# A change to a kernel

A Trainium2 kernel in raw Bass. Each change is traced through the code before it is run; then its result is given, and at the end why.

## The inputs

From the reference program:

~~~python
kernel_name = 'mk_decoder_postln_d1_seqx_r8_c2f9c2'
~~~

The reference program's inputs, by name, type and shape:

~~~text
x: float32 [4, 256, 128]
ctx_1024: float32 [4, 512, 128]
mask_1x1xSxS2_bk1: bool [1, 1, 256, 512]
L0_attn_Q: float32 [16, 64, 128]
L0_attn_K: float32 [16, 64, 128]
L0_attn_V: float32 [16, 64, 128]
L0_attn_O: float32 [128, 1024]
L0_xattn_Wq: float32 [128, 128]
L0_xattn_bq: float32 [128]
L0_xattn_Wk: float32 [128, 128]
L0_xattn_bk: float32 [128]
L0_xattn_Wv: float32 [128, 128]
L0_xattn_bv: float32 [128]
L0_xattn_Wo: float32 [128, 128]
L0_xattn_bo: float32 [128]
L0_ffn_norm_weight: float32 [128]
L0_ffn_gate_w: float32 [8, 128]
L0_ffn_w1: float32 [8, 256, 128]
L0_ffn_b1: float32 [8, 256]
L0_ffn_w2: float32 [8, 128, 256]
L0_ffn_b2: float32 [8, 128]
~~~

## The kernel

This version passes the check below. Parts that the changes do not touch are left out, as marked.

~~~python
from contextlib import ExitStack
import concourse.bass as bass
from concourse import mybir
F32 = mybir.dt.float32
BF16 = mybir.dt.bfloat16
U8 = mybir.dt.uint8
U32 = mybir.dt.uint32
I32 = mybir.dt.int32
ALU = mybir.AluOpType
ACT = mybir.ActivationFunctionType
AX = mybir.AxisListType
B, S, D = 4, 256, 128
SK = 512
H, DH = 16, 64
XH, XD = 16, 8
E, F = 8, 256
P = 128
QT = S // P
KT = SK // P
TILES = B * QT
# ... lines 21 to 25 left out
LN_EPS = 1e-5
# ... lines 27 to 51 left out
class Plan:
    def __init__(self, tiles):
        self.tiles, self.n, self.t0 = tiles, len(tiles), tiles[0]
# ... lines 55 to 57 left out
        self.k0, self.width = tiles[0] * P, self.n * P
# ... lines 59 to 64 left out
def build(nc, x, ctx_in, mask, aQ, aK, aV, aO, Wq, bq, Wk, bk, Wv, bv, Wo, bo, norm_w, gate_w,
          w1, b1, w2, b2, c_ident, c_causal, c_rope, c_fill, c_iota, out):
    with ExitStack() as top:
        def sb(name, shape, dt=F32, scope=top):
            return scope.enter_context(nc.sbuf_tensor(name, shape, dt))
        def sem(name):
            return top.enter_context(nc.semaphore(name))
        x_n = sb("x_n", [P, TILES, D])
# ... lines 73 to 75 left out
        b2_n = sb("b2_n", [E, D])
        neghalf = sb("neghalf", [P, TILES])
        iota = sb("iota", [P, E])
        big = sb("big", [P, 2 * H * D])
        ps = [top.enter_context(nc.psum_tensor(f"ps{i}", [P, 512], F32)) for i in range(2)]
        ps2 = [top.enter_context(nc.psum_tensor(f"pd{i}", [P, 1024], F32)) for i in range(2)]
# ... lines 82 to 89 left out
        with ExitStack() as att:
            identb = sb("identb", [P, P], BF16, att)
            early_open = sb("early_open", [1, 1], I32, att)
            xw_T = sb("xw_T", [P, 4, D], scope=att)
            xws_T = sb("xws_T", [P, 2, D], scope=att)
            cols_s = sb("cols_s", [P, 2], scope=att)
            bv_bc = sb("bv_bc", [P, D], scope=att)
            bo_bc = sb("bo_bc", [P, D], scope=att)
# ... lines 98 to 101 left out
            x1b = sb("x1b", [P, TILES, D], scope=att)
            x1c = sb("x1c", [P, QT, D], scope=att)
            x1_T = sb("x1_T", [P, S], scope=att)
            z_T = sb("z_T", [P, 8, S], scope=att)
            o_T = sb("o_T", [P, 8, D], scope=att)
            rot = sb("rot", [P, 2, SK], scope=att)
            q_parts = sb("q_parts", [P, PARTS, S], BF16, att)
            res = sb("res", [P, QT, D], scope=att)
            stats = sb("stats", [P, QT, 6], scope=att)
            mv = sb("mv", [P, QT, 2], scope=att)
            rstd = sb("rstd", [P, QT], scope=att)
# ... lines 113 to 117 left out
def out_proj(nc, bank, z_T, o_T, q):
    for j in range(8):
        last = nc.tensor.matmul(bank[:, q * D:(q + 1) * D], z_T[:, j, q * P:(q + 1) * P], o_T[:, j, :],
                                start=(j == 0), stop=(j == 7))
    return last
def moments(nc, ch, res, stats, mv, ready, passed):
    for q in range(QT):
        ch.link(nc.vector.bn_stats(stats[:, q, :], res[:, q, :]), passed=passed)
        last = nc.vector.bn_aggr(mv[:, q, :], stats[:, q, :])
    last.then_inc(ready, 1)
def normalise(nc, res, mv, rstd, dst, ready):
    for q in range(QT):
        last = nc.vector.tensor_scalar(dst[:, q, :], res[:, q, :], mv[:, q, 0:1], rstd[:, q:q + 1],
                                       ALU.subtract, ALU.mult)
    last.then_inc(ready, 1)
def both(row):
    return row.rearrange("p (a d) -> p a d", a=1).broadcast_to((P, QT, D))
# ... lines 135 to 139 left out
def q_round(eng, g, b, value, stored, loaded):
    q_parts, q_parts_d, q_op = g["q_parts"], g["q_parts_d"], g["q_op"]
    eng.dma_start(q_parts_d[b].rearrange("h d a k -> (h d) (a k)"),
                  q_parts[:, :, :].rearrange("p a k -> p (a k)")).then_inc(stored, 16)
    eng.wait_ge(stored, value)
# ... lines 145 to 148 left out
def row_scores_unit(nc, pe, g, plan, b, i, done):
    ps, q_op, k_op, identb, maskb = (g[k] for k in ("ps", "q_op", "k_op", "identb", "maskb"))
    h0, q = i // QT * plan.heads, i % QT
    for hh in range(plan.heads):
        dst = ps[i % 2][:, hh * plan.width:(hh + 1) * plan.width]
        ks = slice(plan.k0, plan.k0 + plan.width)
        nc.tensor.matmul(dst, identb[:, :], maskb[:, q, ks], start=True, stop=False)
        last = nc.tensor.matmul(dst, q_op[0:SROWS, h0 + hh, b * S + q * P:b * S + (q + 1) * P],
                                k_op[0:SROWS, b, h0 + hh, ks], start=False, stop=True)
# ... lines 158 to 163 left out
def self_block(nc, g):
# ... lines 165 to 169 left out
    (x_n, x1b, x1c, x1_T, ident, identb, xw_T, xws_T, cols, cols_s, bv_bc, bo_bc, b2_n, rope, maskb, mask_T, v_aug,
     neghalf, iota, ps, ps2, psx, k_parts_d, q_parts_d, k_op, q_op, z_T, o_T, rot, q_parts, big, ops_loaded, res,
     stats, mv, rstd) = (
        g[k] for k in ("x_n", "x1b", "x1c", "x1_T", "ident", "identb", "xw_T", "xws_T", "cols", "cols_s", "bv_bc",
                       "bo_bc", "b2_n", "rope", "maskb", "mask_T", "v_aug", "neghalf", "iota", "ps", "ps2", "psx",
                       "k_parts_d", "q_parts_d", "k_op", "q_op", "z_T", "o_T", "rot", "q_parts", "big",
                       "ops_loaded", "res", "stats", "mv", "rstd"))
    early_open, row_scores, row_max = g["early_open"], g["row_scores"], g["row_max"]
    with ExitStack() as st:
        def sb(name, shape, dt=F32):
            return st.enter_context(nc.sbuf_tensor(name, shape, dt))
        def sem(name):
            return g["top"].enter_context(nc.semaphore(name))
        qk_T = big[:, 0:H * D].rearrange("p (h d) -> p h d", h=H)
        v_n = big[:, H * D:2 * H * D].rearrange("p (t f) -> p t f", t=QT)
# ... lines 185 to 194 left out
        ctx_n = sb("ctx_n", [P, KT, D])
        ctx_T = sb("ctx_T", [P, SK])
        k_parts = sb("k_parts", [P, PARTS, SK], BF16)
        rows = sb("rows", [27, D])
        rows_s = sb("rows_s", [2, D])
# ... lines 200 to 205 left out
        xw_raw = prob_T[:, 0:4, 0:D]
# ... lines 207 to 222 left out
        dve_chain = sem("dve_chain"); dve_ln = sem("dve_ln"); dve_q = sem("dve_q"); pool_chain = sem("pool_chain")
# ... lines 224 to 278 left out
        psS = [ps2[0][:, 0:512], ps2[0][:, 512:1024], ps2[1][:, 0:512], ps2[1][:, 512:1024]]
# ... lines 280 to 284 left out
        def _(sp):
            half = lambda w, n: w[n * H // 2:(n + 1) * H // 2].rearrange("(j two) h m -> (two h) j m", two=2)
            xv = x.rearrange("b (t p) m -> p (b t) m", p=P)
            for n in range(2):
                sp.dma_start(q_raw[:, 4 * n:4 * n + 4, :], half(aQ, n)).then_inc(ld_qk[n], 16)
# ... lines 290 to 294 left out
            for n, w in enumerate((Wq, Wk, Wv, Wo)):
# ... lines 296 to 301 left out
            sp.dma_start(bv_bc[:, :], one(bv).broadcast_to((P, D))).then_inc(ld_bc, 16)
            sp.dma_start(bo_bc[:, :], one(bo).broadcast_to((P, D))).then_inc(ld_bc, 16)
            sp.dma_start(iota[:, :], c_iota.broadcast_to((P, E))).then_inc(ld_bc, 16)
# ... lines 305 to 309 left out
            def body(pl, plan):
# ... lines 311 to 313 left out
                ks = slice(plan.k0, plan.k0 + plan.width)
# ... lines 315 to 330 left out
            def program(plan):
                body(Place(0, True, False), plan)
                with sp.Fori(0, B - 2) as i:
# ... lines 334 to 337 left out
        def _(pool):
            pool.memset(neghalf[:, :], -0.5).then_inc(consts_ready, 1)
            pool.memset(v_aug[:, :, :, :, XD:XD + 1], 1.0).then_inc(consts_ready, 1)
            def body(pl):
                b = pl.b
                for h in range(H):
                    s = h % 4
                    pool.wait_ge(rinv_ready, b * H + h + 1)
                    nc.gpsimd.tensor_tensor(prob[:, s, 0:P], prob[:, s, 0:P],
                                            rinv[:, s, 0:1].broadcast_to((P, P)), ALU.mult)
                    nc.gpsimd.tensor_tensor(prob[:, s, P:3 * P], prob[:, s, P:3 * P],
                                            rinv[:, s, 1:2].broadcast_to((P, S)), ALU.mult).then_inc(prob_ready, 1)
                    if h == 8 and not pl.first:
                        ch = Steps(pool, pool_chain, b - 1, 1)
                        wait_alone(pool, passed, var_ready, b)
                        ch.link(nc.gpsimd.tensor_scalar(rstd[:, :], mv[:, :, 1], LN_EPS, None, ALU.add))
                        nc.gpsimd.tensor_tensor(rstd[:, :], rstd[:, :], neghalf[:, 0:QT],
                                                ALU.pow).then_inc(rstd_ready, 1)
                        ch.done()
            body(Place(0, True, False))
            with pool.Fori(0, B - 2) as i:
# ... lines 359 to 361 left out
        def _(act):
            half = lambda w, n: w[n * H // 2:(n + 1) * H // 2].rearrange("(j two) h m -> (two h) j m", two=2)
            for n in range(2):
                act.dma_start(k_raw[:, 4 * n:4 * n + 4, :], half(aK, n)).then_inc(ld_qk[n], 16)
            act.dma_start(ident[:, :], c_ident).then_inc(ld_id, 16)
            one = lambda v: v.rearrange("(a n) -> a n", a=1)
            for r0, n, v in ((0, 1, one(bq)), (1, 1, one(bk)), (2, 1, one(norm_w)), (3, E, gate_w),
                             (11, 2 * E, b1.rearrange("e (t p) -> (e t) p", p=P))):
# ... lines 370 to 427 left out
            def program(plan):
                for t in range(H):
                    step(Place(0, True, False), plan, t)
                with act.Fori(0, B - 2) as i:
# ... lines 432 to 437 left out
        def _(pe):
# ... lines 439 to 473 left out
            def item(pl, plan, name):
# ... lines 475 to 484 left out
                elif name == "ctx":
                    pe.wait_ge(ld_ctx, (b + 1) * 16)
                    for c, kt in enumerate(plan.tiles):
# ... lines 488 to 528 left out
                else:
                    pe.wait_ge(proj_act, pl.emptied("xt"))
                    for n, w in enumerate((xw_T[:, 0, :], xws_T[:, 0, :])):
                        last = nc.tensor.matmul(bank[:, n * S:(n + 1) * S], w, x1_T[:, :], start=True, stop=True)
                    last.then_inc(proj_ready, 1)
            def score_four(pl, h):
# ... lines 535 to 543 left out
                for g2 in range(2):
                    j = (h // 2 + g2) % 4
                    two = [(psS[2 * g2 + i], slice(DH * i, DH * (i + 1))) for i in range(2)]
# ... lines 547 to 562 left out
            def pv_four(pl, h):
# ... lines 564 to 570 left out
                for h2 in (h, h + 2):
                    pe.wait_ge(prob_T_copied, b * H + h2 + 2 + 2)
                    z = psZ[:, (h2 - h) * P:(h2 - h) * P + S]
                    two = [(h2 + i, slice(DH * i, DH * (i + 1))) for i in range(2)]
# ... lines 575 to 603 left out
            def program(plan):
                for t in range(H):
                    step(Place(0, True, False), plan, t)
                with pe.Fori(0, B - 2) as i:
# ... lines 608 to 613 left out
        def _(dve):
# ... lines 615 to 622 left out
            nc.vector.tensor_scalar(maskb[:, :, :], mask_raw[:, :, :], NEG_MASK, None, ALU.mult).then_inc(maskb_ready, 1)
# ... lines 624 to 646 left out
            def mask_scores(b, h):
# ... lines 648 to 650 left out
                nc.vector.tensor_tensor_reduce(prob[:, s, 0:P], psS[h % 4][:, 0:P], causal[:, P:2 * P], -1.0,
                                               3.0e38, ALU.add, ALU.min, nmax[:, s, 0:1])
                nc.vector.tensor_tensor_reduce(prob[:, s, P:3 * P], psS[h % 4][:, P:3 * P], causal[:, :], -1.0,
                                               3.0e38, ALU.add, ALU.min, nmax[:, s, 1:2]).then_inc(masked, 1)
# ... lines 655 to 658 left out
            def item(pl, plan, name, ch, chl, chq):
# ... lines 660 to 680 left out
                elif name in ("k0", "k1"):
# ... lines 682 to 688 left out
                    nc.vector.scalar_tensor_tensor(rot[:, n, 0:width], bank[:, 0:width], bias,
                                                   rope[:, n, plan.k0:plan.k0 + width], ALU.add,
                                                   ALU.mult).then_inc(proj_dve, 1)
                    if n == 1:
                        dve.wait_ge(proj_dve, pl.emptied("k1"))
                        r0, r1 = rot[:, 0, 0:width], rot[:, 1, 0:width]
                        ch.link(nc.vector.tensor_tensor(r0, r0, r1, ALU.add))
# ... lines 696 to 701 left out
                elif name == "cv":
                    heads = lambda v, t: v.rearrange("p (t h d) -> p t h d", t=t, h=XH)
                    nc.vector.tensor_tensor(v_aug[:, b, plan.t0:, :, 0:XD].rearrange("p t h d -> p t h d"),
                                            heads(bank[:, 0:width], plan.n),
                                            heads(bv_bc[:, :], 1).broadcast_to((P, plan.n, XH, XD)),
                                            ALU.add).then_inc(proj_dve, 1)
                elif name in ("o0", "o1"):
                    q = int(name[1])
                    nc.vector.tensor_tensor(res[:, q, :], bank[:, q * D:(q + 1) * D],
                                            x_n[:, bass.ds(2 * b - 2 + q, 1), :].rearrange("p a d -> p (a d)"),
                                            ALU.add).then_inc(proj_dve, 1)
                    if q == 1:
                        dve.wait_ge(proj_dve, pl.emptied("o1"))
                        moments(nc, chl, res, stats, mv, var_ready, passed)
                elif name == "q":
                    for n, bias in enumerate((cols, cols_s)):
                        last = nc.vector.scalar_tensor_tensor(rot[:, n, 0:S], bank[:, n * S:(n + 1) * S], bias[:, 0:1],
                                                              rope[:, n, 0:S], ALU.add, ALU.mult)
                    last.then_inc(proj_dve, 1)
            def body(pl, plan):
                b = pl.b
                ch = Steps(dve, dve_chain, b, 4)
                chl = Steps(dve, dve_ln, b - 1, 2)
                chq = Steps(dve, dve_q, b - 1, 4)
                for t in range(H + 4 if pl.last else H):
                    if t < H and t % 4 == 0:
                        mask_scores(b, t)
                    if t <= H and (t >= 1 or not pl.first):
                        invert(b, t - 1)
                    if t < H and t % 4 != 3:
                        mask_scores(b, t + 1)
                    if pl.last:
                        for rb, i in row_units(plan, t):
                            dve.wait_ge(row_scores, rb * plan.rows + i + 1)
                            row_max_unit(nc, g, plan, rb, i, row_max)
                    if t == 10 and not pl.first:
                        dve.wait_ge(rstd_ready, b)
                        normalise(nc, res, mv, rstd, x1c, x1_ready)
                        dve.wait_ge(x1_ready, b)
                        nc.vector.tensor_tensor(x1b[:, bass.ds(2 * b - 2, 2), :], x1c[:, :, :], both(bo_bc[:, :]),
                                                ALU.add)
                    if t == (13 if pl.last else 15) and not pl.first:
                        dve.wait_ge(proj_dve, pl.emptied("q"))
                        chq.link(nc.vector.tensor_tensor(rot[:, 0, 0:S], rot[:, 0, 0:S], rot[:, 1, 0:S], ALU.add))
                        dve.wait_ge(qparts_stored, (b - 1) * 16 + 1)
                        split_queries(nc, chq, rot, q_parts, qparts_ready)
                    if t == 15 and not pl.last:
                        dve.wait_ge(proj_ready, pl.made("v3"))
                        copy_xb(b + 1)
                    for name in pl.items(t):
                        if by(name) == "dve":
                            item(pl, plan, name, ch, chl, chq)
                ch.done()
                if not pl.first:
                    chl.done()
                    chq.done()
            take_y(0, 1, ps[0])
            take_y(1, 2, ps[1])
            copy_xb(0)
            take_y(2, 3, ps[0])
            take_y(3, 4, ps[1])
            def program(plan):
                body(Place(0, True, False), plan)
                with dve.Fori(0, B - 2) as i:
                    body(Place(i + 1, False, False), plan)
                body(Place(B - 1, False, True), plan)
            for_either(dve, early_open, program)
def mixture(nc, g, st, sem, c):
    passed = g["passed"]
    (x2_n, ident, cols, b2_n, neghalf, iota, ps, ps2, psx, out) = (
        g[k] for k in ("x2_n", "ident", "cols", "b2_n", "neghalf", "iota", "ps", "ps2", "psx", "out"))
    (t_n, t_T, w1_T, w2_T, w1_cur, old, t_copied, w_copied, w1c_ready, out_taken, z_copied, z_normed,
     x2c_copied) = (
        c[k] for k in ("t_n", "t_T", "w1_T", "w2_T", "w1_cur", "old", "t_copied", "w_copied", "w1c_ready",
                       "out_taken", "z_copied", "z_normed", "x2c_copied"))
    GATE_COL, B1_COL = 3, 11
    HALF = TOK // 2
    def sb(name, shape, dt=F32):
        return st.enter_context(nc.sbuf_tensor(name, shape, dt))
    logits = sb("logits", [P, TILES, E])
    top8 = sb("top8", [P, TILES, 8])
    idx8 = sb("idx8", [P, TILES, 8], U32)
    idx = sb("idx", [P, TILES, 2])
    gap = sb("gap", [P, TILES])
    tgap = sb("tgap", [P, TILES])
    wts = sb("wts", [P, 2, TILES])
    comb = sb("comb", [P, TILES, E])
    comb2 = sb("comb2", [P, TILES, E])
    hid = old[1].rearrange("p (s t n) -> p s t n", s=2, t=2)
    acc = old[2][:, 0:TILES * D].rearrange("p (t d) -> p t d", d=D)
    fin = old[2][:, TILES * D:2 * TILES * D].rearrange("p (t d) -> p t d", d=D)
    comb_T = old[3][0:E, 0:TOK]
    gate_T = old[3][0:E, TOK:2 * TOK]
    stats = sb("statsm", [P, TILES, 6])
    mv = sb("mvm", [P, TILES, 2])
    rstd = sb("rstdm", [P, TILES])
    gates = sem("gates"); gates_T = sem("gates_T"); gates_copied = sem("gates_copied"); gap_ready = sem("gap_ready")
    tgap_ready = sem("tgap_ready"); comb_ready = sem("comb_ready"); comb_turned = sem("comb_turned")
    comb_copied = sem("comb_copied"); bias_ready = sem("bias_ready")
    hid_ready = sem("hid_ready"); gelu_done = sem("gelu_done"); o_ready = sem("o_ready")
    o_added = sem("o_added"); varm_ready = sem("varm_ready"); rstdm_ready = sem("rstdm_ready")
    fin_ready = sem("fin_ready"); stored = sem("stored"); chain = sem("dvem_chain")
# ... lines 804 to 818 stand in the diff
            nc.gpsimd.tensor_copy(w1_cur[:, slot, :, :], w1_T[:, bass.ds(2 * e, 2), :]).then_inc(w1c_ready, 1)
# ... lines 820 to 831 stand in the diff
            nc.scalar.activation(w1_cur[:, e, :, :], w1_T[:, 2 * e:2 * e + 2, :], ACT.Copy).then_inc(w1c_ready, 1)
        act.sem_inc(gelu_done, 4)
        def take_gates(hf):
            act.wait_ge(gates_T, hf + 1)
            nc.scalar.activation(gate_T[:, hf * HALF:(hf + 1) * HALF], ps2[0][0:E, hf * HALF:(hf + 1) * HALF],
                                 ACT.Copy).then_inc(gates_copied, 1)
        def gelu(e, slot, units=range(4)):
            for u in units:
                hf, t = u // 2, u % 2
                act.wait_ge(o_ready, e * 2 + 2)
                wait_alone(act, passed, hid_ready, e * 4 + 8 + u + 1)
                nc.scalar.activation(hid[:, slot, t, hf * HALF:(hf + 1) * HALF], psH[u][:, :], ACT.Gelu,
                                     bias=cols[:, bass.ds(B1_COL + 2 * e + t, 1)]).then_inc(gelu_done, 1)
        for hf in range(2):
            take_gates(hf)
            gelu(0, 0, range(2 * hf, 2 * hf + 2))
        gelu(1, 1, range(2))
        act.wait_ge(gap_ready, 1)
        nc.scalar.activation(tgap[:, :], gap[:, :], ACT.Tanh, scale=0.5).then_inc(tgap_ready, 1)
        gelu(1, 1, range(2, 4))
        for hf in range(2):
            act.wait_ge(comb_turned, hf + 1)
            nc.scalar.activation(comb_T[:, hf * HALF:(hf + 1) * HALF], ps2[hf][0:E, 512:1024],
                                 ACT.Copy).then_inc(comb_copied, 1)
        with act.Fori(1, E // 2) as i:
            gelu(2 * i, 0)
            gelu(2 * i + 1, 1)
    def tensor(pe, turn_tokens):
        pe.sem_inc(hid_ready, 8)
        pe.sem_inc(o_ready, 4)
        def gates_of(hf):
            nc.tensor.matmul(ps2[0][0:E, hf * HALF:(hf + 1) * HALF], cols[:, GATE_COL:GATE_COL + E],
                             t_T[:, hf * HALF:(hf + 1) * HALF], start=True, stop=True).then_inc(gates_T, 1)
        def hidden(e, slot, units=range(4)):
            pe.wait_ge(w1c_ready, e + 1)
            for u in units:
                hf, t = u // 2, u % 2
                pe.wait_ge(gelu_done, e * 4 + u + 1)
                nc.tensor.matmul(psH[u][:, :], w1_cur[:, slot, t, :], t_T[:, hf * HALF:(hf + 1) * HALF],
                                 start=True, stop=True).then_inc(hid_ready, 1)
        def outputs(e, slot, rnd, halves=range(2)):
            pe.wait_ge(gelu_done, e * 4 + 4 + 4)
            for hf in halves:
                pe.wait_ge(o_added, rnd * 2 + hf + 1)
                for c in range(4):
                    for t in range(2):
                        last = nc.tensor.matmul(psO[hf][:, c * D:(c + 1) * D],
                                                hid[:, slot, t, (4 * hf + c) * P:(4 * hf + c + 1) * P],
                                                w2_T[:, bass.ds(2 * e + t, 1), :].rearrange("p a d -> p (a d)"),
                                                start=(t == 0), stop=(t == 1))
                last.then_inc(o_ready, 1)
        pe.wait_ge(w_copied, E)
        pe.wait_ge(t_copied, B - 1 + 1)
        pe.wait_ge(out_taken, B + 2)
        pe.wait_ge(z_copied, 4 * B + 1)
        pe.wait_ge(z_normed, 4 * B + 1)
        gates_of(0)
        hidden(0, 0, range(2))
        turn_tokens(B - 1, ps2[1][:, 512:1024])
        pe.wait_ge(t_copied, B + 1)
        gates_of(1)
        hidden(0, 0, range(2, 4))
        pe.wait_ge(gates_copied, 2)
        for t in range(TILES):
            last = nc.tensor.transpose(ps2[0][:, t * E:(t + 1) * E], gate_T[:, t * P:(t + 1) * P], ident[0:E, 0:E])
        last.then_inc(gates, 1)
        hidden(1, 1)
        outputs(0, 0, 0, range(1))
        pe.wait_ge(comb_ready, 1)
        for hf in range(2):
            for c in range(4):
                last = nc.tensor.transpose(ps2[hf][0:E, 512 + c * P:512 + (c + 1) * P], comb[:, 4 * hf + c, :],
                                           ident[:, :])
            last.then_inc(comb_turned, 1)
        outputs(0, 0, 0, range(1, 2))
        for hf in range(2):
            pe.wait_ge(comb_copied, hf + 1)
            pe.wait_ge(o_added, 2 + hf + 1)
            for c in range(4):
# ... lines 911 to 922 stand in the diff
        mean_squares(B - 1)
        scale_tokens(B - 1)
        take_tokens(B - 1, ps2[1][:, 512:1024])
        dve.wait_ge(gates, 1)
        ch.link(nc.vector.tensor_copy(logits[:, :, :], ps2[0][:, 0:TILES * E].rearrange("p (t e) -> p t e", t=TILES)))
        for t in range(TILES):
            last = nc.vector.max(top8[:, t, :], logits[:, t, :])
        ch.link(last)
        for t in range(TILES):
            last = nc.vector.max_index(idx8[:, t, :], top8[:, t, :], logits[:, t, :])
        ch.link(last)
        nc.vector.tensor_tensor(gap[:, :], top8[:, :, 1], top8[:, :, 0], ALU.subtract).then_inc(gap_ready, 1)
        ch.link(nc.vector.tensor_copy(idx[:, :, :], idx8[:, :, 0:2]))
        dve.wait_ge(x2c_copied, B + 1)
        for hf in range(2):
            nc.vector.tensor_scalar(acc[:, 4 * hf:4 * hf + 4, :], x2_n[:, 4 * hf:4 * hf + 4, :], 2.0, None,
                                    ALU.mult).then_inc(o_added, 1)
        dve.wait_ge(tgap_ready, 1)
        nc.vector.tensor_scalar(wts[:, 0, :], tgap[:, :], -0.5, 0.5, ALU.mult, ALU.add)
        ch.link(nc.vector.tensor_scalar(wts[:, 1, :], tgap[:, :], 0.5, 0.5, ALU.mult, ALU.add))
        bc = lambda v: v.rearrange("p (t a) -> p t a", a=1).broadcast_to((P, TILES, E))
        experts = iota[:, :].rearrange("p (a e) -> p a e", a=1).broadcast_to((P, TILES, E))
        nc.vector.tensor_tensor(comb[:, :, :], experts, bc(idx[:, :, 0]), ALU.is_equal)
        ch.link(nc.vector.tensor_tensor(comb2[:, :, :], experts, bc(idx[:, :, 1]), ALU.is_equal))
        nc.vector.tensor_tensor(comb[:, :, :], comb[:, :, :], bc(wts[:, 0, :]), ALU.mult)
        ch.link(nc.vector.tensor_tensor(comb2[:, :, :], comb2[:, :, :], bc(wts[:, 1, :]), ALU.mult))
        nc.vector.tensor_tensor(comb[:, :, :], comb[:, :, :], comb2[:, :, :], ALU.add).then_inc(comb_ready, 1)
        ch.done()
        def add(e, hf, rnd):
            dve.wait_ge(o_ready, e * 2 + 4 + hf + 1)
            dve.wait_ge(o_added, rnd * 2 + hf + 1)
            for c in range(4):
                t = 4 * hf + c
                last = nc.vector.scalar_tensor_tensor(acc[:, t, :], psO[hf][:, c * D:(c + 1) * D],
                                                      comb[:, t, bass.ds(e, 1)], acc[:, t, :], ALU.mult, ALU.add)
            last.then_inc(o_added, 1)
        dve.wait_ge(comb_ready, 1)
        for hf in range(2):
            add(0, hf, 0)
        for hf in range(2):
            dve.wait_ge(bias_ready, hf + 1)
# ... lines 964 to 985 stand in the diff
    moe.sync, moe.gpsimd, moe.scalar, moe.tensor, moe.vector = sync, gpsimd, scalar, tensor, vector
    return moe
def cross_and_moe_block(nc, g):
    passed = g["passed"]
    (x_n, x1b, x1c, x1_T, x2_n, ident, identb, xw_T, xws_T, cols, cols_s, bo_bc, rope, maskb, mask_T, v_aug, neghalf,
     ps, ps2, psx, k_op, q_op, z_Ts, o_T, rot, q_parts, big, res, stats, mv, rstd, ops_loaded, w_loaded,
     early_open, nmax, row_scores, row_max) = (
        g[k] for k in ("x_n", "x1b", "x1c", "x1_T", "x2_n", "ident", "identb", "xw_T", "xws_T", "cols", "cols_s",
                       "bo_bc", "rope", "maskb", "mask_T", "v_aug", "neghalf", "ps", "ps2", "psx", "k_op", "q_op",
                       "z_T", "o_T", "rot", "q_parts", "big", "res", "stats", "mv", "rstd", "ops_loaded",
                       "w_loaded", "early_open", "nmax", "row_scores", "row_max"))
    with ExitStack() as st:
        def sb(name, shape, dt=F32):
            return st.enter_context(nc.sbuf_tensor(name, shape, dt))
        def sem(name):
            return g["top"].enter_context(nc.semaphore(name))
        nrest = sb("nrest", [P, QT, XH])
        m_parts = sb("m_parts", [P, QT, PARTS, XH], BF16)
        m_T = sb("m_T", [PARTS * XH, S], BF16)
        v_cur = sb("v_cur", [P, KT, XH, XD + 1])
        prob = sb("probx", [P, 4, 4 * S])
        z_aug = sb("z_aug", [P, 2, S])
        rsum = sb("rsumx", [P, QT, 4])
        z_n = sb("z_n", [P, QT, XH, XD])
        z_T = sb("z_Tx", [P, S])
        mid = sb("mid", [P, QT, D])
        x2c = sb("x2c", [P, QT, D])
        ms = sb("ms", [P, QT])
        rms = sb("rms", [P, QT])
        t_n = sb("t_n", [P, QT, D])
        t_T = sb("t_T", [P, TOK])
        old = [k_op[:, b, :, :].rearrange("p h k -> p (h k)").bitcast(F32) for b in range(B)]
        w1_T = old[0][:, 0:E * F].rearrange("p (n f) -> p n f", f=P)
        w2_T = old[0][:, E * F:2 * E * F].rearrange("p (n d) -> p n d", d=D)
        w1_cur = sb("w1_cur", [P, 2, 2, P])
        o_made = sem("o_made"); o_out = sem("o_out"); var3_ready = sem("var3_ready"); rstd3_ready = sem("rstd3_ready")
        x13_ready = sem("x13_ready"); x1t_ready = sem("x1t_ready"); x1t_copied = sem("x1t_copied")
        q_proj = sem("q_proj"); qparts3_ready = sem("qparts3_ready"); q3_stored = sem("q3_stored")
        q3_loaded = sem("q3_loaded"); x1b_ready = sem("x1b_ready"); tail_chain = sem("tail_chain")
        pool_tail = sem("pool_tail"); psum_zeroed = sem("psum_zeroed")
        q3_out = sem("q3_out")
        x2c_copied = sem("x2c_copied"); ms_ready = sem("ms_ready"); rms_ready = sem("rms_ready")
        t_ready = sem("t_ready"); t_turned = sem("t_turned"); t_copied = sem("t_copied"); pool_rms = sem("pool_rms")
        w_turned = sem("w_turned"); w_copied = sem("w_copied"); w1c_ready = sem("w1c_ready")
        mparts_ready = sem("mparts_ready")
        shift_turned = sem("shift_turned"); shift_copied = sem("shift_copied"); shift_loaded = sem("shift_loaded")
        v_ready = sem("v_ready"); col_scores = sem("col_scores"); probs = sem("probs"); pv_done = sem("pv_done")
        z_copied = sem("zx_copied"); z_turned = sem("z_turned"); z_normed = sem("z_normed")
        norm_chain = sem("norm_chain"); zn_turned = sem("zn_turned"); zn_copied = sem("zn_copied")
        out_ready = sem("out_ready"); out_taken = sem("out_taken"); var_ready = sem("varx_ready")
        x2_done = sem("x2_done"); ln_chain = sem("ln_chain"); pool_chain = sem("poolx_chain"); pool_ln = sem("pool_ln")
        ALL_OPS = 16 * (OPS_FIXED + B * OPS_K + (B - 1) * OPS_Q)
        w1_raw = big[:, 0:E * F].rearrange("p (n d) -> p n d", d=D)
        w2_raw = big[:, E * F:2 * E * F].rearrange("p (e f) -> p e f", e=E)
        NORM_COL = 2
        ROWS_BEFORE_NORM = 1
        psW = [ps2[0][:, 0:512], ps2[0][:, 512:1024], ps2[1][:, 0:512], ps2[1][:, 512:1024]]
        psz = psx[1][:, 0:S]
        psm = ps[1][:, 0:S]
        def bodies(eng, body):
            body(0, True, True, False)
            body(1, False, True, False)
            with eng.Fori(2, B) as b:
                body(b, False, False, False)
            body(B, False, False, True)
        def due(step, n, first, last):
            gr = step // n - 1
            return gr if step % n == 0 and (gr >= 0 or not first) and (gr < 0 or not last) else None
        moe = mixture(nc, g, st, sem, locals())
        block = st.enter_context(nc.Block())
        @block.sync
        def _(sp):
            sp.sem_inc(shift_loaded, 1)
            def shift(b):
                sp.wait_ge(shift_copied, b + 1)
                sp.dma_start(q_op[SROWS:TROWS, :, bass.ds(b * S, S)], m_T[:, :]).then_inc(shift_loaded, 16)
            for b in range(ROW_LEAD):
                shift(b)
            sp.wait_ge(qparts3_ready, 1)
            q_round(sp, g, B - 1, 16, q3_stored, q3_loaded)
            for n in range(2):
                es = slice(n * E // 2, (n + 1) * E // 2)
                sp.dma_start(w1_raw[:, n * E:(n + 1) * E, :],
                             g["w1"][es].rearrange("e (t p) d -> p (e t) d", p=P)).then_inc(w_loaded[n], 16)
                sp.dma_start(w2_raw[:, es, :], g["w2"][es].rearrange("e d f -> d e f")).then_inc(w_loaded[n], 16)
            with sp.Fori(ROW_LEAD, B) as b:
# ... lines 1072 to 1075 left out
        def _(pool):
            pool.sem_inc(x2_done, 1)
            def program(plan):
                def shift_parts(b):
                    ch = Steps(pool, pool_chain, b, 4)
# ... lines 1081 to 1089 left out
                def layer_norm(b):
                    ch = Steps(pool, pool_ln, b, 3)
                    wait_alone(pool, passed, var_ready, b + 1)
                    ch.link(nc.gpsimd.tensor_scalar(rstd[:, :], mv[:, :, 1], LN_EPS, None, ALU.add))
                    ch.link(nc.gpsimd.tensor_tensor(rstd[:, :], rstd[:, :], neghalf[:, 0:QT], ALU.pow))
                    wide = lambda v: v.rearrange("p (q a) -> p q a", a=1).broadcast_to((P, QT, D))
                    ch.link(nc.gpsimd.tensor_tensor(mid[:, :, :], res[:, :, :], wide(mv[:, :, 0]), ALU.subtract))
                    pool.wait_ge(t_ready, b + 1)
                    pool.wait_ge(x2c_copied, b + 1)
                    nc.gpsimd.tensor_tensor(x2c[:, :, :], mid[:, :, :], wide(rstd[:, :]), ALU.mult).then_inc(x2_done, 1)
# ... lines 1100 to 1102 left out
                    ch.link(nc.gpsimd.tensor_scalar(rms[:, :], ms[:, :], RMS_EPS, None, ALU.add))
                    nc.gpsimd.tensor_tensor(rms[:, :], rms[:, :], neghalf[:, 0:QT], ALU.pow).then_inc(rms_ready, 1)
# ... lines 1105 to 1108 left out
                nc.gpsimd.tensor_scalar(rstd[:, :], mv[:, :, 1], LN_EPS, None, ALU.add).then_inc(pool_tail, 1)
                pool.wait_ge(pool_tail, 1)
                nc.gpsimd.tensor_tensor(rstd[:, :], rstd[:, :], neghalf[:, 0:QT], ALU.pow).then_inc(rstd3_ready, 1)
                for b in range(ROW_LEAD, B):
                    shift_parts(b)
                with pool.Fori(0, B) as b:
# ... lines 1115 to 1118 left out
        def _(act):
            act.sem_inc(probs, 2)
            act.sem_inc(z_copied, 1)
            def take_w(n):
                act.wait_ge(w_turned, n + 1)
                dst = (w1_T, w2_T)[n % 2]
# ... lines 1125 to 1132 left out
            def program(plan):
                n, units = plan.n, plan.units
                def exps(b, u):
                    act.wait_ge(col_scores, b * units + u + 1)
                    act.wait_ge(pv_done, b * units + u + 1)
                    nc.scalar.activation(prob[:, u % 4, :], ps2[u % 2][:, :], ACT.Exp).then_inc(probs, 1)
# ... lines 1139 to 1143 left out
                def body(b, first, rows, last):
                    for u in range(OUT_STEP + 1 if last else units):
# ... lines 1146 to 1150 left out
                        if u == 1 and not last:
                            act.wait_ge(pv_done, b * units + 4)
                            nc.scalar.activation(v_cur[:, plan.tiles[0]:, :, :].rearrange("p t h d -> p (t h d)"),
                                                 v_aug[:, b, plan.tiles[0]:, :, :].rearrange("p t h d -> p (t h d)"),
# ... lines 1155 to 1169 left out
        def _(pe):
# ... lines 1171 to 1179 left out
            def tail_queries():
                pe.wait_ge(x1t_copied, 1)
                for n, w in enumerate((xw_T[:, 0, :], xws_T[:, 0, :])):
# ... lines 1183 to 1205 left out
            def program(plan):
# ... lines 1207 to 1210 left out
                def col_unit(b, u):
                    gr, kt = u // n, plan.tiles[u % n]
                    pe.wait_ge(probs, b * units + u + 1)
                    for hh in range(4):
                        dst = ps2[u % 2][:, hh * S:(hh + 1) * S]
# ... lines 1216 to 1219 left out
                def pv_unit(b, u):
                    gr, kt = u // n, plan.tiles[u % n]
# ... lines 1222 to 1301 left out
        def _(dve):
            dve.wait_ge(o_made, 2)
            nc.vector.tensor_tensor(res[:, :, :], psx[0][:, 0:S].rearrange("p (q d) -> p q d", q=QT),
                                    x_n[:, 2 * B - 2:2 * B, :], ALU.add).then_inc(o_out, 1)
            dve.wait_ge(o_out, 1)
            moments(nc, Steps(dve, tail_chain, 0, 2), res, stats, mv, var3_ready, passed)
# ... lines 1308 to 1313 left out
            def mean_squares(bb):
                dve.wait_ge(x2_done, bb + 1 + 1)
                nc.vector.tensor_copy(x2_n[:, bass.ds(2 * bb, 2), :], x2c[:, :, :]).then_inc(x2c_copied, 1)
                for q in range(QT):
                    last = nc.vector.tensor_tensor_reduce(t_n[:, q, :], x2c[:, q, :], x2c[:, q, :], 1.0 / D, 0.0, ALU.mult,
                                                          ALU.add, ms[:, q:q + 1])
                last.then_inc(ms_ready, 1)
            def scale_tokens(bb):
                dve.wait_ge(rms_ready, bb + 1)
                for q in range(QT):
                    last = nc.vector.tensor_scalar(t_n[:, q, :], x2c[:, q, :], rms[:, q:q + 1], None, ALU.mult)
                last.then_inc(t_ready, 1)
            def take_tokens(bb, bank):
                dve.wait_ge(t_turned, bb + 1)
                nc.vector.tensor_scalar(t_T[:, bass.ds(bb * S, S)], bank[:, 0:S], cols[:, NORM_COL:NORM_COL + 1], None,
                                        ALU.mult).then_inc(t_copied, 1)
            def tail_norm():
                dve.wait_ge(rstd3_ready, 1)
                normalise(nc, res, mv, rstd, x1c, x13_ready)
                dve.wait_ge(x13_ready, 1)
                nc.vector.tensor_tensor(x1b[:, 2 * B - 2:2 * B, :], x1c[:, :, :], both(bo_bc[:, :]),
                                        ALU.add).then_inc(x1b_ready, 1)
            def tail_queries():
                ch = Steps(dve, tail_chain, 0, 4, base=2)
                dve.wait_ge(q_proj, 2)
                for n, bias in enumerate((cols, cols_s)):
                    last = nc.vector.scalar_tensor_tensor(rot[:, n, 0:S], psx[1][:, n * S:(n + 1) * S], bias[:, 0:1],
                                                          rope[:, n, 0:S], ALU.add, ALU.mult)
# ... lines 1342 to 1344 left out
                ch.link(nc.vector.tensor_tensor(rot[:, 0, 0:S], rot[:, 0, 0:S], rot[:, 1, 0:S], ALU.add))
                split_queries(nc, ch, rot, q_parts, qparts3_ready)
                ch.done()
            def program(plan):
# ... lines 1349 to 1352 left out
                def norm_z(b, gr):
# ... lines 1354 to 1360 left out
                    nc.vector.tensor_tensor(z_n[:, :, h0:h0 + 4, :], z[:, :, :, 0:XD],
                                            rsum[:, :, :].rearrange("p q (h a) -> p q h a", a=1).broadcast_to((P, QT, 4, XD)),
                                            ALU.mult).then_inc(z_normed, 1)
                def body(b, first, rows, last_body):
                    for u in range(OUT_STEP + 1 if last_body else units):
# ... lines 1366 to 1382 left out
                        if u == OUT_STEP and not first:
# ... lines 1384 to 1387 left out
                            nc.vector.tensor_tensor(res[:, :, :], psm.rearrange("p (q d) -> p q d", q=QT),
                                                    x1b[:, bass.ds(2 * b - 2, 2), :], ALU.add).then_inc(out_taken, 1)
                            dve.wait_ge(out_taken, b + 2)
                            ch = Steps(dve, ln_chain, b - 1, 2)
                            moments(nc, ch, res, stats, mv, var_ready, passed)
# ... lines 1393 to 1401 left out
def _constants():
# ... lines 1403 to 1413 left out
    return {"ident": np.eye(P, dtype=np.float32), "causal": causal, "rope": rope, "fill": fill,
            "iota": np.arange(E, dtype=np.float32)[None, :]}
def kernel(**inputs):
# ... lines 1417 to 1431 left out
    args.append(nc.dram_tensor("out_0", (B, S, D), F32, kind="ExternalOutput").ap())
# ... lines 1433 to 1435 left out
~~~

## The check

Each version is built for the chip and then run in the instruction-level simulator with its race detector on. The run must end, and the outputs must be finite and agree with the reference within bounds. A version can fail by a data race, a semaphore race, a deadlock, NaN or inf, wrong values, a read of memory that it has not written, or a refusal by the build. The simulator fills memory that was never written with NaN and refuses most reads of bytes that still belong to an earlier tile.

## Change 1, to the kernel above

~~~diff
--- before.py
+++ after.py
@@ -804,15 +804,17 @@
     pool_chain = sem("poolm_chain")
     psH = [ps[0], ps[1], psx[0], psx[1]]
     psO = [ps2[0][:, 0:512], ps2[1][:, 0:512]]
+    psL = [ps2[0][:, 512:1024], ps2[1][:, 512:1024]]
+    PARTS_OUT = [slice(0, 4), slice(4, 6), slice(6, 8)]
     class Programs:
         pass
     moe = Programs()
     def sync(sp):
         ov = out.rearrange("b (t p) m -> p (b t) m", p=P)
-        for hf in range(2):
-            sp.wait_ge(fin_ready, hf + 1)
-            sp.dma_start(ov[:, 4 * hf:4 * hf + 4, :], fin[:, 4 * hf:4 * hf + 4, :]).then_inc(stored, 16)
-        sp.wait_ge(stored, 32)
+        for n, part in enumerate(PARTS_OUT):
+            sp.wait_ge(fin_ready, n + 1)
+            sp.dma_start(ov[:, part, :], fin[:, part, :]).then_inc(stored, 16)
+        sp.wait_ge(stored, 16 * len(PARTS_OUT))
     def gpsimd(pool):
         def copy_w1(e, slot):
             pool.wait_ge(hid_ready, e * 4 + 4)
@@ -820,12 +822,11 @@
         with pool.Fori(1, E // 2) as i:
             copy_w1(2 * i, 0)
             copy_w1(2 * i + 1, 1)
-        for hf in range(2):
-            half = slice(4 * hf, 4 * hf + 4)
-            pool.wait_ge(varm_ready, hf + 1)
-            nc.gpsimd.tensor_scalar(rstd[:, half], mv[:, half, 1], LN_EPS, None, ALU.add).then_inc(pool_chain, 1)
-            pool.wait_ge(pool_chain, hf + 1)
-            nc.gpsimd.tensor_tensor(rstd[:, half], rstd[:, half], neghalf[:, half], ALU.pow).then_inc(rstdm_ready, 1)
+        for n, part in enumerate(PARTS_OUT):
+            pool.wait_ge(varm_ready, n + 1)
+            nc.gpsimd.tensor_scalar(rstd[:, part], mv[:, part, 1], LN_EPS, None, ALU.add).then_inc(pool_chain, 1)
+            pool.wait_ge(pool_chain, n + 1)
+            nc.gpsimd.tensor_tensor(rstd[:, part], rstd[:, part], neghalf[:, part], ALU.pow).then_inc(rstdm_ready, 1)
     def scalar(act):
         for e in range(2):
             act.wait_ge(w_copied, 1)
@@ -911,12 +912,27 @@
                 last = nc.tensor.matmul(psO[hf][:, c * D:(c + 1) * D], comb_T[:, (4 * hf + c) * P:(4 * hf + c + 1) * P],
                                         b2_n[:, :], start=True, stop=True)
             last.then_inc(bias_ready, 1)
-        with pe.Fori(0, E // 2 - 1) as i:
+        with pe.Fori(0, E // 2 - 2) as i:
             hidden(2 * i + 2, 0)
             outputs(2 * i + 1, 1, 2 * i + 2)
             hidden(2 * i + 3, 1)
             outputs(2 * i + 2, 0, 2 * i + 3)
-        outputs(E - 1, 1, E)
+        hidden(E - 2, 0)
+        outputs(E - 3, 1, E - 2)
+        hidden(E - 1, 1)
+        def last_outputs(hf, cs, bank):
+            pe.wait_ge(gelu_done, (E - 1) * 4 + 4 + 2 * hf + 2)
+            for c in cs:
+                for t in range(2):
+                    last = nc.tensor.matmul(bank[:, c * D:(c + 1) * D], hid[:, 1, t, (4 * hf + c) * P:(4 * hf + c + 1) * P],
+                                            w2_T[:, 2 * E - 2 + t, :], start=(t == 0), stop=(t == 1))
+            last.then_inc(o_ready, 1)
+        outputs(E - 2, 0, E - 1, range(1))
+        last_outputs(0, range(4), psL[0])
+        outputs(E - 2, 0, E - 1, range(1, 2))
+        last_outputs(1, range(2), psL[1])
+        pe.wait_ge(o_added, 2 * E + 1)
+        last_outputs(1, range(2, 4), psO[0])
     def vector(dve, mean_squares, scale_tokens, take_tokens):
         LINKS = 7
         ch = Steps(dve, chain, 0, LINKS)
@@ -964,22 +980,38 @@
             dve.wait_ge(o_added, 2 + hf + 1)
             nc.vector.tensor_tensor(acc[:, 4 * hf:4 * hf + 4, :], psO[hf].rearrange("p (t d) -> p t d", t=4),
                                     acc[:, 4 * hf:4 * hf + 4, :], ALU.add).then_inc(o_added, 1)
-        with dve.Fori(1, E - 1) as e:
+        with dve.Fori(1, E - 2) as e:
             for hf in range(2):
                 add(e, hf, e + 1)
-        for hf in range(2):
-            add(E - 1, hf, E)
-            dve.wait_ge(o_added, 2 * (E + 1) + hf + 1)
-            for t in range(4 * hf, 4 * hf + 4):
+        MADE, ADDED = 2 * (E - 2) + 4, 2 * E
+        def add_part(nth, bank, e, tiles, earlier):
+            dve.wait_ge(o_ready, MADE + nth + 1)
+            dve.wait_ge(o_added, earlier)
+            for t in tiles:
+                last = nc.vector.scalar_tensor_tensor(acc[:, t, :], bank[:, t % 4 * D:(t % 4 + 1) * D], comb[:, t, e:e + 1],
+                                                      acc[:, t, :], ALU.mult, ALU.add)
+            last.then_inc(o_added, 1)
+        def part_moments(n, nth):
+            dve.wait_ge(o_added, ADDED + nth + 1)
+            tiles = range(PARTS_OUT[n].start, PARTS_OUT[n].stop)
+            for t in tiles:
                 last = nc.vector.bn_stats(stats[:, t, :], acc[:, t, :])
             last.then_inc(chain, 1)
-            dve.wait_ge(chain, LINKS + hf + 1)
-            for t in range(4 * hf, 4 * hf + 4):
+            dve.wait_ge(chain, LINKS + n + 1)
+            for t in tiles:
                 last = nc.vector.bn_aggr(mv[:, t, :], stats[:, t, :])
             last.then_inc(varm_ready, 1)
-        for hf in range(2):
-            dve.wait_ge(rstdm_ready, hf + 1)
-            for t in range(4 * hf, 4 * hf + 4):
+        add_part(0, psO[0], E - 2, range(0, 4), ADDED - 1)
+        add_part(1, psL[0], E - 1, range(0, 4), ADDED + 1)
+        part_moments(0, 1)
+        add_part(2, psO[1], E - 2, range(4, 8), ADDED)
+        add_part(3, psL[1], E - 1, range(4, 6), ADDED + 3)
+        part_moments(1, 3)
+        add_part(4, psO[0], E - 1, range(6, 8), ADDED + 3)
+        part_moments(2, 4)
+        for n, part in enumerate(PARTS_OUT):
+            dve.wait_ge(rstdm_ready, n + 1)
+            for t in range(part.start, part.stop):
                 last = nc.vector.tensor_scalar(fin[:, t, :], acc[:, t, :], mv[:, t, 0:1], rstd[:, t:t + 1],
                                                ALU.subtract, ALU.mult)
             last.then_inc(fin_ready, 1)
~~~

### Trace

1. Hunks in order.
   - Names and `sync`: `psL` (second halves of `ps2[0]`, `ps2[1]`) and `PARTS_OUT` (tiles 0-3, 4-5, 6-7). Output stores go from two to three, on `fin_ready` and `stored`.
   - `gpsimd`: the rstd step goes from two halves to three parts, on `varm_ready`, `pool_chain` and `rstdm_ready`.
   - `tensor`: the loop is shortened to `Fori(0, E // 2 - 2)`, with experts 5 to 7 peeled. `last_outputs` writes `psL[0]`, `psL[1]`, `psO[0]`, with waits on `gelu_done` and `o_added`.
   - `vector`: the loop is shortened to `Fori(1, E - 2)`. `add_part` and `part_moments` replace the last adds, touching `acc`, `stats`, `mv`, `chain`, `o_added`. The final normalise runs over three parts.

2. Store hunk. `fin_ready` is incremented once per part by the vector engine, reaching 1, 2, 3. `sp` waits for 1, 2, 3, and three stores of 16 give 48 = `16 * len(PARTS_OUT)`. Intermediate values of `stored` are never waited on, so the shared DMA semaphore is read only at its full total. Slices 4+2+2 cover all eight tiles of `ov`.

3. GpSimd hunk. `varm_ready` gets one increment per `part_moments`, three in all. `pool_chain` gains one per part and is waited at 1, 2, 3, which holds `pow` behind the add. The shapes `rstd[:, part]`, `mv[:, part, 1]` and `neghalf[:, part]` are all [128, 4] or [128, 2], in SBUF, legal for this engine. Parts are disjoint bytes, so a later part written while the vector engine reads an earlier one does not overlap it.

4. PE expert sequence. The old loop ran i=0,1,2: `hidden(2i+2,0)`, `outputs(2i+1,1,2i+2)`, `hidden(2i+3,1)`, `outputs(2i+2,0,2i+3)`, then `outputs(7,1,8)`. The new loop stops after i=1, with `outputs(4,0,5)` last. Then come `hidden(6,0)`, `outputs(5,1,6)`, `hidden(7,1)`, `outputs(6,0,7)` in two halves, and expert 7 in three pieces. Every expert appears once in its slot.

5. Can the hidden and GELU handshake block? `hid_ready` starts at 8 and `gelu_done` at 4. `hidden(7)` unit u waits for 28+u+1 = 29+u, which is GELU of expert 6 unit u (4+24+u+1). `gelu(6)` waits `o_ready` 14, made by outputs(4); `gelu(7)` waits 16, made by outputs(5), issued before `hidden(7,1)`. Slot 1 of `hid` is therefore free before it is overwritten. No wait points forward.

6. `gelu_done` in `last_outputs`. For hf=0 it is 28+4+0+2 = 34. Expert 7 unit u gives 33+u, so 34 covers u=0,1, which are hf=0 with t=0,1. For hf=1 it is 36, covering u=2,3. The columns `(4*hf+c)*P` stay within the half just waited for.

7. `o_ready` counts. It starts at 4; experts 0 to 5 bring it to 16 = `MADE`. Issue order on PE gives 17 (expert 6 half 0), 18 (`psL[0]`), 19 (expert 6 half 1), 20 (`psL[1]`), 21 (`psO[0]` again). `add_part(nth)` waits 17+nth on banks psO[0], psL[0], psO[1], psL[1], psO[0]. The banks match in order. The Trainium skill's TensorE page says matmuls start and complete in program order, so each last increment covers its group.

8. `o_added` counts. Initial scaling gives 2, `add(0)` 4, bias 6. Loop e=1 waits 5 and 6 and leaves 8; e=3 leaves 12; the last trip e=5 leaves 16 = `ADDED`.
   - Part 0 waits 15 (tiles 0-3 after expert 5), leaves 17.
   - Part 1 waits 17, leaves 18; moments wait 16+1+1 = 18.
   - Part 2 waits 16 (tiles 4-7 after expert 5), leaves 19.
   - Part 3 waits 19, leaves 20; moments wait 20.
   - Part 4 waits 19 (tiles 6-7 written by part 2), leaves 21; moments wait 21.

   Every same-engine read of `acc` has a semaphore behind its writer, and only the vector engine increments this count.

9. Are the PSUM banks free when PE writes them? Expert 6 halves wait `o_added` 15 and 16, exactly the readers `add(5,0)` and `add(5,1)`. The reuse of `psO[0]` follows `pe.wait_ge(o_added, 2 * E + 1)` = 17, reached when part 0 has read it. While part 0 reads `psO[0]`, PE writes `psL[0]`; 512 fp32 is 2 KiB, so that is a separate bank of `ps2[0]`.

10. Is `psL` itself free? Its last printed users are the comb transposes into `ps2[hf][0:E, 512 + ...]`, read by ScalarE into `comb_T`. PE waits `comb_copied` 1 and 2 before the bias matmuls, long before `last_outputs`. Earlier ScalarE reads of these banks precede that copy on a strict FIFO queue, and `take_tokens` of `ps2[1][:, 512:1024]` is behind `t_copied` B+1. The comb data touched only partitions 0 to 7, but the new matmuls write all 128 with `start=(t == 0)`, so stale bits and bytes do not enter.

11. Do two start flags in one bank lose a sum? Within each c, t=0 and t=1 run back to back, so a group is complete before the next clears the bits. A later start leaves finished data untouched, as the PSUM page of the Trainium skill states. The second use of `psO[0]` writes columns c=2,3 only; part 4 reads tiles 6, 7 with `t % 4` = 2, 3. `psL[1]` gets c=0,1 and part 3 reads tiles 4, 5. No unwritten column is read.

12. Operands. `w2_T[:, 2 * E - 2 + t, :]` is index 14 or 15 of 16, the rows of expert 7, shape [128,128]. `comb[:, t, e:e + 1]` is [128,1]. Output width is 128 within a 512-column bank. These match the earlier dynamic forms.

13. Moments and the tail. `ch.link` before the adds occurs seven times, equal to `LINKS`; `chain` then reaches 8, 9, 10, waited as `LINKS + n + 1`. `bn_aggr` thus sees complete `stats`. `fin` is computed after `rstdm_ready` n+1, which itself follows `varm_ready`, so `mv`, `rstd` and `acc` are complete. A cycle is absent: PE's wait for 17 needs only part 0, which needs `o_ready` 17, already issued. Pool's w1 copies precede its rstd waits and depend only on earlier hidden units.

14. Weighing. The helpers `Steps` and `wait_alone` have left-out bodies, but the new code uses plain waits of the same form as the removed code. The addition order per tile stays expert 6 then 7, so values agree. The riskiest new access is the rewrite of `psO[0]` for tiles 6-7, closed by `pe.wait_ge(o_added, 2 * E + 1)`. No fault was found; the forecast is a pass.

Verdict before the run: it passes the check (chance of passing: 91 in 100).

### Result

The version passed the check. It also gave the right result on a Trainium2 chip.

## Why change 1 passed

A near version failed with a data race:

~~~text
PsumBankConflict: PSUM bank conflict (core 0): DVE READ(pd1) and the earlier PE WRITE(pd1) both use PSUM bank 5, partitions 0-31, and nothing orders them: the earlier instruction is PE instruction #1473 and engine DVE is only synchronized with PE instructions through #1469.
Prior Instruction I-8722 :  PE Matmult out=[dt.float32@pd1_set+896:[[1024, 128], [1, 128]]] in=[dt.float32@k_op_set+3968:[[16384, 128], [1, 128]], dt.float32@k_op_set+8064:[[16384, 128], [1, 128]]] start_tensor_calc=False stop_tensor_calc=True tile_size=(128, 128) tile_position=(0, 0)  update:S[o_ready]++1
[cut]
~~~

From that version to this one:

~~~diff
--- before.py
+++ after.py
@@ -921,16 +921,17 @@
         outputs(E - 3, 1, E - 2)
         hidden(E - 1, 1)
-        def last_outputs(hf, cs):
+        def last_outputs(hf, cs, bank):
             pe.wait_ge(gelu_done, (E - 1) * 4 + 4 + 2 * hf + 2)
             for c in cs:
                 for t in range(2):
-                    last = nc.tensor.matmul(psL[hf][:, c * D:(c + 1) * D], hid[:, 1, t, (4 * hf + c) * P:(4 * hf + c + 1) * P],
+                    last = nc.tensor.matmul(bank[:, c * D:(c + 1) * D], hid[:, 1, t, (4 * hf + c) * P:(4 * hf + c + 1) * P],
                                             w2_T[:, 2 * E - 2 + t, :], start=(t == 0), stop=(t == 1))
             last.then_inc(o_ready, 1)
         outputs(E - 2, 0, E - 1, range(1))
-        last_outputs(0, range(4))
+        last_outputs(0, range(4), psL[0])
         outputs(E - 2, 0, E - 1, range(1, 2))
-        last_outputs(1, range(2))
-        last_outputs(1, range(2, 4))
+        last_outputs(1, range(2), psL[1])
+        pe.wait_ge(o_added, 2 * E + 1)
+        last_outputs(1, range(2, 4), psO[0])
     def vector(dve, mean_squares, scale_tokens, take_tokens):
         LINKS = 7
@@ -1007,5 +1008,5 @@
         add_part(3, psL[1], E - 1, range(4, 6), ADDED + 3)
         part_moments(1, 3)
-        add_part(4, psL[1], E - 1, range(6, 8), ADDED + 3)
+        add_part(4, psO[0], E - 1, range(6, 8), ADDED + 3)
         part_moments(2, 4)
         for n, part in enumerate(PARTS_OUT):
~~~

The easiest place to break is expert 7's last piece, tiles 6-7. Its matmuls run while the vector engine may still be reading expert 7's earlier piece, tiles 4-5, from `psL[1]`.

The near version wrote both pieces to `psL[1]`, in disjoint columns. `add_part(3, psL[1], ...)` waits only for `o_ready` 20, the increment of the first piece. The four matmuls of `range(2, 4)` follow on PE with nothing between them and that read. The message fits: the write is at `pd1_set+896`, which is 512 + 3*128, so c=3. It is PE #1473, and the reader is synchronized only through #1469, four matmuls earlier. The message names the write and a vector-engine read of pd1; that the read is `add_part(3, ...)` is likely. The rule is in the message and in the Trainium skill's PSUM page: two engines must be ordered per bank and quadrant, whatever the columns.

Here the last piece goes to `psO[0]`, bank 2 by the allocation order, behind `pe.wait_ge(o_added, 2 * E + 1)`. That value, 17, comes from `add_part(0, psO[0], ...)`, the bank's last reader. The later vector reads before part 4 use `psL[0]`, `psO[1]` and `psL[1]`, all other banks. `add_part(4, psO[0], ...)` then waits for `o_ready` 21.

The trace in hindsight. The forecast was right. Step 9 decided it: the wait for 17 is met only after part 0 has read `psO[0]`. Steps 7 and 8 support it with `o_ready` 17 to 21 and `o_added` 16 to 21; both recount correctly. Step 11 shows that `psL[1]` receives c=0,1 only, though the trace does not spell out that a second piece in that bank would collide. Step 14 leaves open `Steps` and `wait_alone`, whose bodies are left out; the passing run settles that doubt for this version in the simulator, and the chip gave the right result. The near version on a chip: not run.

To carry over. To carry over, as a rule: when a PSUM result is split into pieces with separate semaphore increments so that reading starts earlier, check that no later piece is written, unordered with the read, into the bank and quadrant being read, even in other columns; where a bank is reused, check that the wait can be met only after its last reader has finished.
